# A change to a kernel

A Trainium2 kernel in Tile for eight cores. Each change is traced through the code before it is run; then its result is given, and at the end why.

## The inputs

From the reference program:

~~~python
kernel_name = 'mk_xattn_ffn_d1_seqx_r4_8d5bec'
~~~

The reference program's inputs, by name, type and shape, before any split over the cores:

~~~text
x: bfloat16 [64, 128, 256]
ctx_768: bfloat16 [64, 128, 192]
L0_xattn_Wq: bfloat16 [256, 1024]
L0_xattn_Wk: bfloat16 [192, 1024]
L0_xattn_Wv: bfloat16 [192, 1024]
L0_xattn_Wo: bfloat16 [1024, 256]
L0_xattn_bo: bfloat16 [256]
L0_xattn_q_down: bfloat16 [256, 32]
L0_xattn_q_up: bfloat16 [32, 1024]
L0_xattn_q_alpha: bfloat16 [1]
L0_xattn_k_down: bfloat16 [192, 32]
L0_xattn_k_up: bfloat16 [32, 1024]
L0_xattn_k_alpha: bfloat16 [1]
L0_xattn_v_down: bfloat16 [192, 32]
L0_xattn_v_up: bfloat16 [32, 1024]
L0_xattn_v_alpha: bfloat16 [1]
L0_xattn_o_down: bfloat16 [1024, 32]
L0_xattn_o_up: bfloat16 [32, 256]
L0_xattn_o_alpha: bfloat16 [1]
L0_xattn_Wk_ipa: bfloat16 [192, 1024]
L0_xattn_Wv_ipa: bfloat16 [192, 1024]
L0_ffn_w1: bfloat16 [1024, 256]
L0_ffn_conv_w: bfloat16 [1024, 1, 3]
L0_ffn_conv_b: bfloat16 [1024]
L0_ffn_w2: bfloat16 [256, 1024]
~~~

## The kernel

This version passes the check below.

~~~python
from contextlib import ExitStack
import concourse.bass as bass
import concourse.tile as tile
from concourse import mybir
from concourse.libnrt import PhysicalAddress
from concourse.kernels.custom_comms.operand import get_peer_info
F32 = mybir.dt.float32
BF = mybir.dt.bfloat16
FP16 = mybir.dt.float16
ALU = mybir.AluOpType
ACTF = mybir.ActivationFunctionType
AX = mybir.AxisListType
ET = mybir.EngineType
MAGIC = 12582912.0
SHIFT = 48.0
RANKS = 8
NODE = 128
def input_shard_spec():
    s = (("core_a", "core_b", "hbm"), None, None)
    return {"x": s, "ctx_768": s}
def _routes():
    phys_of = {PhysicalAddress.from_phys(p).to_logical(): p for p in range(NODE)}
    return phys_of
class Plan:
    def __init__(self):
        self.steps = {}
    def add(self, name, fn):
        self.steps[name] = fn
    def play(self, order, warm):
        todo = dict(self.steps)
        for name in order.split():
            if name.startswith("+"):
                warm(int(name[1:]))
            else:
                todo.pop(name)()
        assert not todo, todo
ORDER = """
ln0 ctx0 +2 fqa ctxL0 +1 fq10 lnz0 v001 k12 v100 v101 v011 ln1 k13 v111 fq11 k11 qa0 v010 zT0 D ctx1 qb0 k01 fq01 ikv1 ctxL1 ikv0 k02 k00 fq00 k03
v000 w11 x10 q03 lnz1 q00 q10 q12 x11 w13 zT1 q01 w15 q13 q11 w17 s0 k10 v110 w16 q02 foa s2 pv0 s1 fo6 fo0 pv1 s3 fo4 vw0 pv2 s4 ips0 t00 pv3 s5 fo2
ipn0 pv4 t01 s6 ipt0 vw2 s7 k20 k23 q23 k22 v201 v200 w10 q21 k21 w12 vw4 v210 pv5 vw6 q22 vwd q20 pv6 t10 s8 ips2 pv7 s9 ips1 v211 pv8 s10 t11 ipn1
s11 wo_0 ipn2 v310 v300 qa1 k30 k33 wo0 q32 c10 q30 v301 ipt1 ipt2 k32 wo_2 c20 w14 wo1 c30 k31 q33 q31 v311 tr0 ips3 pv9 cv00 c11 t20 pv10 s12 cv01
c21 wo_4 ipn3 s13 mxa0 pv11 ipt3 cv02 c31 t21 s14 pv12 cv03 wo2 tr1 mx0 pv13 s15 qb1 cv10 tr30 t30 cv11 c12 bc0 wo_6 cv12 mxa1 c13 w20 c22 vq0 pv14
w21 cv13 c32 pv15 mm0_ +3 tr2 +2 cv20 mx1 c23 gd tr31 mm0 cv21 c33 bc1 gs t31 mxa2 cv22 vq1 tr3 wo_7 cv23 c14 cv30 c24 mx2 mm1_ tr32 cv31 c34 mm1 bc2
+1 tr4 vq2 mxa3 +6 cv40 mx3 tr33 mm2_ cv41 mxa4 mm2 bc3 mx4 vq3 +4 tr34 +1 mm3 bc4 vq4 +4 mm4
"""
def kernel(tc, ins, outs):
    nc = tc.nc
    x, ctx = ins["x"], ins["ctx_768"]
    A = {k[len("L0_xattn_"):]: v for k, v in ins.items() if k.startswith("L0_xattn_")}
    w1, conv_w, conv_b, w2 = (ins["L0_ffn_" + n] for n in ("w1", "conv_w", "conv_b", "w2"))
    out_v = outs[0][:, :, :].rearrange("(r b) q d -> q r b d", r=RANKS)
    with (
        tc.tile_pool(name="const", bufs=1) as cp,
        tc.tile_pool(name="small", bufs=3) as sp,
        tc.tile_pool(name="work", bufs=2) as wp,
        tc.tile_pool(name="dram", bufs=1, space=bass.MemoryType.DRAM) as dp,
        tc.tile_pool(name="psA", bufs=2, space=bass.MemoryType.PSUM) as pa,
        tc.tile_pool(name="psB", bufs=4, space=bass.MemoryType.PSUM) as pb,
    ):
        early = ExitStack()
        ep = early.enter_context(tc.tile_pool(name="early", bufs=1))
        def const(shape, dt, name):
            return cp.tile(shape, dt, name=name)
        def scratch(shape, dt, name, tag=None):
            return ep.tile(shape, dt, name=name, tag=tag or name)
        x_sb = const([128, 8, 256], BF, "x_sb")
        c_sb = scratch([128, 8, 192], BF, "c_sb")
        wq_sb = scratch([128, 2, 1024], BF, "wq_sb")
        qd = scratch([128, 2, 32], BF, "qd")
        qu = scratch([32, 1024], BF, "qu")
        alq = const([32, 1], BF, "alq")
        alkv = const([128, 1], BF, "alkv")
        kvd1 = const([128, 128], BF, "kvd1")
        kvd2 = const([64, 128], BF, "kvd2")
        wk1 = const([128, 1024], BF, "wk1")
        wk2 = const([128, 1024], BF, "wk2")
        wv1 = const([128, 1024], BF, "wv1")
        wv2 = const([128, 1024], BF, "wv2")
        wki1 = scratch([128, 1024], BF, "wki1")
        wki2 = scratch([64, 1024], BF, "wki2")
        wvi1 = scratch([128, 1024], BF, "wvi1")
        wvi2 = scratch([64, 1024], BF, "wvi2")
        wo_sb = scratch([128, 8, 256], BF, "wo_sb")
        od = scratch([128, 8, 32], BF, "od")
        ou = scratch([32, 256], BF, "ou")
        alo = const([32, 1], BF, "alo")
        bo_b = const([128, 256], BF, "bo_b")
        w1_sb = scratch([128, 8, 256], BF, "w1_sb")
        w2_sb = scratch([128, 2, 1024], BF, "w2_sb")
        cw = const([128, 8, 3], BF, "cw")
        cb = const([128, 8], BF, "cb")
        ld = nc.sync.dma_start
        la = nc.scalar.dma_start
        ctx_v = ctx[:, :, :].rearrange("b q d -> q b d")
        x_v = x[:, :, :].rearrange("b q d -> q b d")
        lg = nc.gpsimd.dma_start
        ident = const([128, 128], BF, "ident")
        nc.gpsimd.memset(ident[:], 0.0)
        nc.gpsimd.affine_select(out=ident[:], in_=ident[:], compare_op=ALU.not_equal, fill=1.0,
                                base=0, pattern=[[-1, 128]], channel_multiplier=1)
        ld(out=c_sb[:, 0:4], in_=ctx_v[:, 0:4])
        la(out=x_sb[:, 0:4], in_=x_v[:, 0:4])
        for i, n in enumerate(("k", "v")):
            c0 = 64 + 32 * i
            ld(out=kvd1[:, c0:c0 + 32], in_=A[n + "_down"][0:128, :])
            la(out=kvd2[:, c0:c0 + 32], in_=A[n + "_down"][128:192, :])
        la(out=wk1[:], in_=A["Wk"][0:128, :])
        ld(out=wk2[0:64], in_=A["Wk"][128:192, :])
        ld(out=qd[:], in_=A["q_down"][:, :].rearrange("(k p) r -> p k r", p=128))
        la(out=qu[:], in_=A["q_up"][:, :])
        for i, n in enumerate(("k", "v")):
            c0 = 64 + 32 * i
            lg(out=alkv[c0:c0 + 32, :], in_=A[n + "_alpha"][:].partition_broadcast(32))
        lg(out=alq[:], in_=A["q_alpha"][:].partition_broadcast(32))
        la(out=wk2[64:96], in_=A["k_up"][:, :])
        ld(out=wq_sb[:], in_=A["Wq"][:, :].rearrange("(k p) n -> p k n", p=128))
        ld(out=wv1[:], in_=A["Wv"][0:128, :])
        ld(out=wv2[0:64], in_=A["Wv"][128:192, :])
        lg(out=wv2[96:128], in_=A["v_up"][:, :])
        ld(out=c_sb[:, 4:8], in_=ctx_v[:, 4:8])
        ld(out=x_sb[:, 4:8], in_=x_v[:, 4:8])
        ld(out=w1_sb[:], in_=w1[:, :].rearrange("(j p) d -> p j d", p=128))
        ld(out=wki1[:], in_=A["Wk_ipa"][0:128, :])
        ld(out=wki2[:], in_=A["Wk_ipa"][128:192, :])
        ld(out=wvi1[:], in_=A["Wv_ipa"][0:128, :])
        ld(out=wvi2[:], in_=A["Wv_ipa"][128:192, :])
        ld(out=wo_sb[:], in_=A["Wo"][:, :].rearrange("(t p) n -> p t n", p=128))
        ld(out=od[:], in_=A["o_down"][:, :].rearrange("(t p) r -> p t r", p=128))
        ld(out=ou[:], in_=A["o_up"][:, :])
        ld(out=alo[:], in_=A["o_alpha"][:].partition_broadcast(32))
        ld(out=bo_b[:], in_=A["bo"][:].partition_broadcast(128))
        ld(out=cw[:], in_=conv_w[:, :, :].rearrange("(j p) o k -> p j (o k)", p=128))
        ld(out=cb[:], in_=conv_b[:].rearrange("(j p) -> p j", p=128))
        ld(out=w2_sb[:], in_=w2[:, :].rearrange("(k p) n -> p k n", p=128))
        ones = const([128, 128], BF, "ones")
        onesf = const([128, 128], F32, "onesf")
        nhalf = const([128, 8], F32, "nhalf")
        nshift = const([128, 1], F32, "nshift")
        warm = const([128, 512], BF, "warm")
        nc.vector.memset(warm[:].bitcast(mybir.dt.uint32), 0)
        def keep_warm(n):
            p = pb.tile([128, 512], F32, name="pwarm", tag="B") if n else None
            for _ in range(n):
                nc.tensor.matmul(p[:], lhsT=warm[:, 0:128], rhs=warm[:], start=True, stop=True)
        nc.vector.memset(kvd1[:, 0:64], 0.0)
        nc.vector.memset(kvd2[:, 0:64], 0.0)
        nc.vector.memset(nhalf[:], -0.5)
        nc.vector.memset(nshift[:], -SHIFT)
        zT = const([128, 2, 1024], BF, "zT")
        cT1 = const([128, 8, 128], BF, "cT1")
        cT2 = const([128, 8, 128], BF, "cT2")
        cI1 = const([128, 8, 4], BF, "cI1")
        cI2 = const([64, 8, 4], BF, "cI2")
        V = const([128, 2, 2, 16, 65], BF, "V")
        Kbd = const([128, 8, 8, 8], BF, "Kbd")
        Vb = const([128, 8, 8, 8], BF, "Vb")
        VW = const([128, 4, 256], BF, "VW")
        PiT = const([128, 8, 128], BF, "PiT")
        x1 = const([128, 8, 256], F32, "x1")
        xqT = const([128, 2, 8, 130], BF, "xqT")
        res = const([128, 8, 256], BF, "res")
        ril = const([128, 8, 2, 2, 4], F32, "ril")
        vw_d = dp.tile([8, 8, 8, 256], BF, name="vw_d")
        nc.vector.memset(cT1[:, :, 124:128], 0.0)
        nc.vector.memset(cT2[0:64, :, 124:128], 0.0)
        nc.vector.memset(wk2[96:128], 0.0)
        nc.vector.memset(wv2[64:96], 0.0)
        vone = V[:, :, :, :, 64:65].rearrange("p s b h o -> p (s b) (h o)")
        nc.gpsimd.memset(vone, 1.0)
        nc.gpsimd.affine_select(out=vone, in_=vone, compare_op=ALU.is_ge, fill=0.0, base=123,
                                pattern=[[0, 4], [0, 16]], channel_multiplier=-1)
        nc.gpsimd.memset(Kbd[:].bitcast(mybir.dt.uint32), 0)
        nc.gpsimd.memset(Vb[:].bitcast(mybir.dt.uint32), 0)
        nc.gpsimd.memset(PiT[:].bitcast(mybir.dt.uint32), 0)
        nc.gpsimd.memset(xqT[:, :, :, 0:1], 0.0)
        nc.gpsimd.memset(xqT[:, :, :, 129:130], 0.0)
        nc.gpsimd.memset(ones[:], 1.0)
        nc.gpsimd.memset(onesf[:], 1.0)
        st1 = const([128, 8, 6], F32, "st1")
        mv1 = const([128, 8, 2], F32, "mv1")
        ve1 = const([128, 8], F32, "ve1")
        rs1 = const([128, 8], F32, "rs1")
        def ln1(g):
            bs = range(4 * g, 4 * g + 4)
            sl = slice(4 * g, 4 * g + 4)
            for b in bs:
                nc.vector.bn_stats(out=st1[:, b], in_=x_sb[:, b])
                nc.vector.bn_aggr(out=mv1[:, b], in_=st1[:, b])
            nc.vector.tensor_scalar_add(ve1[:, sl], mv1[:, sl, 1], 1e-5)
            nc.gpsimd.tensor_tensor(out=rs1[:, sl], in0=ve1[:, sl], in1=nhalf[:, sl], op=ALU.pow)
        zs = {}
        def ln1z(g):
            bs = range(4 * g, 4 * g + 4)
            z = wp.tile([128, 4, 256], BF, name="z")
            for i, b in enumerate(bs):
                nc.vector.tensor_scalar(out=z[:, i], in0=x_sb[:, b], scalar1=mv1[:, b, 0:1],
                                        scalar2=rs1[:, b:b + 1], op0=ALU.subtract, op1=ALU.mult)
            zs[g] = z
        def ln1t(g):
            z = zs[g]
            pt = pb.tile([128, 2, 4, 128], BF, name="pt", tag="B")
            for i in range(4):
                for k in range(2):
                    nc.tensor.transpose(pt[:, k, i, :], z[:, i, k * 128:(k + 1) * 128], ident[:])
            nc.vector.tensor_copy(zT[:, :, g * 512:(g + 1) * 512], pt[:].rearrange("p k b q -> p k (b q)"))
        def ctxT(g):
            sl = slice(4 * g, 4 * g + 4)
            pc = pb.tile([128, 2, 4, 128], BF, name="pc", tag="B")
            for i in range(4):
                b = 4 * g + i
                nc.tensor.transpose(pc[:, 0, i, :], c_sb[:, b, 0:128], ident[:])
                nc.tensor.transpose(pc[0:64, 1, i, :], c_sb[:, b, 128:192], ident[:])
            nc.vector.tensor_copy(cT1[:, sl, 0:124], pc[:, 0, :, 0:124])
            nc.scalar.copy(cT2[0:64, sl, 0:124], pc[0:64, 1, :, 0:124])
            nc.scalar.copy(cI1[:, sl, :], pc[:, 0, :, 124:128])
            nc.scalar.copy(cI2[:, sl, :], pc[0:64, 1, :, 124:128])
        def ctxL(g):
            sl = slice(4 * g, 4 * g + 4)
            pl = pb.tile([128, 512], F32, name="pl", tag="B")
            nc.tensor.matmul(pl[:], lhsT=kvd1[:], rhs=cT1[:, sl, :], start=True, stop=False)
            nc.tensor.matmul(pl[:], lhsT=kvd2[:], rhs=cT2[0:64, sl, :], start=False, stop=True)
            nc.vector.tensor_scalar(out=cT2[64:128, sl, :], in0=pl[64:128].rearrange("p (b q) -> p b q", b=4),
                                    scalar1=alkv[64:128, :], scalar2=1.0 / 32, op0=ALU.mult, op1=ALU.mult)
        wqe = const([128, 2, 1024], BF, "wqe")
        qdT = scratch([32, 256], BF, "qdT")
        def foldq_a():
            p = pb.tile([32, 256], BF, name="p_qd", tag="B")
            for k in range(2):
                nc.tensor.transpose(p[:, k * 128:(k + 1) * 128], qd[:, k, :], ident[:])
            nc.vector.tensor_scalar(out=qdT[:], in0=p[:], scalar1=alq[:], scalar2=1.0 / 32, op0=ALU.mult, op1=ALU.mult)
        def foldq_b(hf, k):
            pq = pb.tile([128, 512], F32, name="pq", tag="B")
            cs = slice(hf * 512, hf * 512 + 512)
            nc.tensor.matmul(pq[:], lhsT=qdT[:, k * 128:(k + 1) * 128], rhs=qu[:, cs], start=True, stop=False)
            nc.tensor.matmul(pq[:], lhsT=ident[:], rhs=wq_sb[:, k, cs], start=False, stop=True)
            (nc.vector.tensor_copy if k else nc.scalar.copy)(wqe[:, k, cs], pq[:])
        woe = const([128, 8, 256], BF, "woe")
        odT = scratch([32, 1024], BF, "odT")
        def foldo_a():
            p = pb.tile([32, 1024], BF, name="p_od", tag="B")
            for t in range(8):
                nc.tensor.transpose(p[:, t * 128:(t + 1) * 128], od[:, t, :], ident[:])
            nc.vector.tensor_scalar(out=odT[:], in0=p[:], scalar1=alo[:], scalar2=1.0 / 32, op0=ALU.mult, op1=ALU.mult)
        def foldo_b(t):
            pq = pb.tile([128, 2, 256], F32, name="po", tag="B")
            for i in range(2):
                nc.tensor.matmul(pq[:, i], lhsT=odT[:, (t + i) * 128:(t + i + 1) * 128], rhs=ou[:], start=True, stop=False)
                nc.tensor.matmul(pq[:, i], lhsT=ident[:], rhs=wo_sb[:, t + i], start=False, stop=True)
            nc.scalar.copy(woe[:, t:t + 2], pq[:])
        qks = {}
        def proj(g):
            ts = slice(g * 256, (g + 1) * 256)
            sl = slice(2 * g, 2 * g + 2)
            if g not in qks:
                qks[g] = (wp.tile([128, 8, 256], BF, name="qT"), wp.tile([128, 8, 256], BF, name="kT"))
            qT, kT = qks[g]
            def pk(tt):
                p = pb.tile([128, 2, 256], F32, name="pjk", tag="B")
                for i in range(2):
                    cs = slice((2 * tt + i) * 128, (2 * tt + i + 1) * 128)
                    nc.tensor.matmul(p[:, i], lhsT=wk1[:, cs], rhs=cT1[:, sl, :], start=True, stop=False)
                    nc.tensor.matmul(p[:, i], lhsT=wk2[:, cs], rhs=cT2[:, sl, :], start=False, stop=True)
                nc.vector.tensor_copy(kT[:, 2 * tt:2 * tt + 2], p[:])
            def pq(tt):
                p = pb.tile([128, 2, 256], F32, name="pjq", tag="B")
                for i in range(2):
                    cs = slice((2 * tt + i) * 128, (2 * tt + i + 1) * 128)
                    for k in range(2):
                        nc.tensor.matmul(p[:, i], lhsT=wqe[:, k, cs], rhs=zT[:, k, ts], start=k == 0, stop=k == 1)
                nc.scalar.copy(qT[:, 2 * tt:2 * tt + 2], p[:])
            def pv(i, hf):
                b = 2 * g + i
                cs = slice(hf * 512, hf * 512 + 512)
                p = pb.tile([128, 512], F32, name="pjv", tag="B")
                nc.tensor.matmul(p[:], lhsT=cT1[:, b, :], rhs=wv1[:, cs], start=True, stop=False)
                nc.tensor.matmul(p[:], lhsT=cT2[:, b, :], rhs=wv2[:, cs], start=False, stop=True)
                dst = V[:, g % 2, i, hf * 8:hf * 8 + 8, 0:64]
                (nc.scalar.copy if hf else nc.vector.tensor_copy)(dst, p[:].rearrange("p (h d) -> p h d", d=64))
            return pk, pq, pv
        def ipa_kv(which):
            w_1, w_2, dst = ((wki1, wki2, Kbd), (wvi1, wvi2, Vb))[which]
            p = pb.tile([128, 8, 8, 4], F32, name="pki", tag="B")
            for t in range(8):
                cs = slice(t * 128, (t + 1) * 128)
                nc.tensor.matmul(p[:, t], lhsT=w_1[:, cs], rhs=cI1[:], start=True, stop=False)
                nc.tensor.matmul(p[:, t], lhsT=w_2[:, cs], rhs=cI2[:], start=False, stop=True)
            nc.vector.tensor_copy(dst[0:64, :, :, 0:4], p[0:64])
            nc.vector.tensor_copy(dst[64:128, :, :, 4:8], p[64:128])
        vwt = {}
        def ipa_vw(t):
            if t == 0:
                vwt[0] = scratch([64, 8, 256], BF, "vws", "tmp4")
            vws = vwt[0]
            p = pb.tile([64, 2, 256], F32, name="pvw", tag="B")
            for i in range(2):
                nc.tensor.matmul(p[:, i], lhsT=Vb[:, t + i].rearrange("p b c -> p (b c)"), rhs=woe[:, t + i, :], start=True, stop=True)
            nc.scalar.copy(vws[:, t:t + 2], p[:])
        def vw_dma():
            vws = vwt[0]
            for b in range(8):
                (ld if b % 2 else la)(out=vw_d[b].rearrange("t c n -> c t n"), in_=vws[b * 8:(b + 1) * 8])
            vsrc = vw_d[:].rearrange("(g r) t c n -> r (t c) g n", r=2)
            for r in range(2):
                (ld if r else la)(out=VW[64 * r:64 * r + 64], in_=vsrc[r])
        pis = {}
        def ipa_s(g):
            qT = qks[g][0]
            p = pb.tile([128, 2, 8, 8], F32, name="psi", tag="B")
            for i in range(2):
                for t in range(8):
                    nc.tensor.matmul(p[:, i, t], lhsT=qT[:, t, i * 128:(i + 1) * 128], rhs=Kbd[:, t, 2 * g + i, :], start=True, stop=True)
            s4 = p[:].rearrange("p b t (h j) -> p (b t h) j", j=4)
            mx = sp.tile([128, 32], F32, name="imx")
            nc.vector.tensor_reduce(out=mx[:], in_=s4, axis=AX.X, op=ALU.max)
            sd = wp.tile([128, 32, 4], F32, name="isd")
            nc.vector.tensor_tensor(out=sd[:], in0=s4, in1=mx[:].unsqueeze(2).to_broadcast([128, 32, 4]), op=ALU.subtract)
            pe = wp.tile([128, 32, 4], F32, name="ipe")
            pis[g] = pe
            nc.scalar.activation(pe[:], sd[:], ACTF.Exp, scale=0.125)
        def ipa_n(g):
            pe = pis[g]
            sm = sp.tile([128, 32], F32, name="ism")
            nc.vector.tensor_reduce(out=sm[:], in_=pe[:], axis=AX.X, op=ALU.add)
            nc.vector.reciprocal(sm[:], sm[:])
            pi = wp.tile([128, 128], BF, name="ipi")
            nc.gpsimd.tensor_tensor(out=pi[:].rearrange("p (h j) -> p h j", j=4), in0=pe[:],
                                    in1=sm[:].unsqueeze(2).to_broadcast([128, 32, 4]), op=ALU.mult)
            pis[g] = pi
        def ipa_t(g):
            pi = pis[g]
            pt = pb.tile([128, 128], BF, name="pit", tag="B")
            nc.tensor.transpose(pt[:], pi[:], ident[:])
            for r in range(2):
                nc.vector.tensor_copy(PiT[64 * r:64 * r + 64, 2 * g + r, :], pt[64 * r:64 * r + 64])
        ots = {}
        def attn(g, safe=False):
            ons, ps = {}, {}
            def s_step(i, hf):
                qT, kT = qks[g]
                bs = slice(i * 128, (i + 1) * 128)
                st = pa.tile([128, 2, 4, 128], F32, name="st", tag="A")
                for ii in range(4):
                    t = hf * 4 + ii
                    for r in range(2):
                        rs = slice(64 * r, 64 * r + 64)
                        a, c = (qT, kT) if safe else (kT, qT)
                        nc.tensor.matmul(st[:, r, ii], lhsT=a[rs, t, bs], rhs=c[rs, t, bs], start=True, stop=True)
                P = wp.tile([128, 2, 4, 128], BF, name="P", bufs=3)
                ps[i, hf] = P
                if safe:
                    s8 = st[:].rearrange("p r i k -> p (r i) k")[:, :, 0:124]
                    m8 = sp.tile([128, 8], F32, name="m8")
                    nc.vector.tensor_reduce(out=m8[:], in_=s8, axis=AX.X, op=ALU.max)
                    sd = fp.tile([128, 8, 124], F32, name="sd8")
                    nc.vector.tensor_tensor(out=sd[:], in0=s8, in1=m8[:].unsqueeze(2).to_broadcast([128, 8, 124]), op=ALU.subtract)
                    Pn = fp.tile([128, 8, 128], BF, name="Pn")
                    nc.vector.memset(Pn[:, :, 124:128], 0.0)
                    nc.scalar.activation(Pn[:, :, 0:124], sd[:], ACTF.Exp, scale=0.125)
                    pt = pb.tile([128, 8, 128], BF, name="ptp", tag="B")
                    for h in range(8):
                        nc.tensor.transpose(pt[:, h], Pn[:, h], ident[:])
                    nc.vector.tensor_copy(P[:].rearrange("p r i q -> p (r i) q"), pt[:])
                else:
                    nc.scalar.activation(P[:], st[:], ACTF.Exp, bias=nshift[:], scale=0.125)
            def pv_step(i, hf):
                b = 2 * g + i
                P = ps[i, hf]
                if hf == 0:
                    ons[i] = wp.tile([128, 8, 2, 64], BF, name="On")
                On = ons[i]
                for q2 in range(2):
                    o = pb.tile([128, 2, 2, 65], F32, name="o", tag="B")
                    for r in range(2):
                        for ii in range(2):
                            t = hf * 4 + q2 * 2 + ii
                            nc.tensor.matmul(o[:, r, ii], lhsT=P[:, r, q2 * 2 + ii, :], rhs=V[:, g % 2, i, 2 * t + r, :], start=True, stop=True)
                    ri = ril[:, b, hf, :, 2 * q2:2 * q2 + 2]
                    nc.vector.reciprocal(ri, o[:, :, :, 64])
                    t0 = hf * 4 + q2 * 2
                    nc.vector.tensor_tensor(out=On[:, t0:t0 + 2].rearrange("p i r d -> p r i d"), in0=o[:, :, :, 0:64],
                                            in1=ri.unsqueeze(3).to_broadcast([128, 2, 2, 64]), op=ALU.mult)
            def t_step(i):
                On = ons[i]
                ot = pb.tile([128, 8, 128], BF, name="ot", tag="B")
                for t in range(8):
                    nc.tensor.transpose(ot[:, t], On[:, t].rearrange("p r d -> p (r d)"), ident[:])
                if i == 0:
                    ots[g] = wp.tile([128, 2, 8, 128], BF, name="OT")
                nc.scalar.copy(ots[g][:, i], ot[:])
            return s_step, pv_step, t_step
        ws1 = const([128, 1], F32, "ws1")
        ws2 = const([128, 1], F32, "ws2")
        W1 = const([128, 2, 8, 3, 128], BF, "W1")
        W2 = const([128, 8, 256], BF, "W2")
        qwp = {}
        def quant_a(src, key):
            part = const([128, 1], F32, "wpart%d" % key)
            qwp[key] = part
            flat = src[:].rearrange("p a b -> p (a b)")
            lt = scratch([128, 2048], BF, "wlt", "tmp4")
            nc.scalar.activation(lt[:], flat, ACTF.Abs, accum_out=part[:])
        def quant_b(src, dst, ws, key):
            part = qwp[key]
            flat = src[:].rearrange("p a b -> p (a b)")
            lt = scratch([128, 2048], BF, "wlt", "tmp4")
            p = pb.tile([128, 1], F32, name="pw", tag="B")
            nc.tensor.matmul(p[:], lhsT=onesf[:], rhs=part[:], start=True, stop=True)
            nc.vector.tensor_scalar(out=ws[:], in0=p[:], scalar1=1.0 / 262144, scalar2=1e-5, op0=ALU.mult, op1=ALU.max)
            th = sp.tile([128, 2], F32, name="wth")
            nc.vector.tensor_scalar(out=th[:, 0:1], in0=ws[:], scalar1=0.5, scalar2=None, op0=ALU.mult)
            nc.vector.tensor_scalar(out=th[:, 1:2], in0=ws[:], scalar1=-0.5, scalar2=None, op0=ALU.mult)
            nc.vector.tensor_scalar(out=lt[:], in0=flat, scalar1=th[:, 1:2], scalar2=None, op0=ALU.is_lt)
            gt = dst[:].rearrange("p a b -> p (a b)")
            nc.vector.tensor_scalar(out=gt, in0=flat, scalar1=th[:, 0:1], scalar2=None, op0=ALU.is_gt)
            nc.gpsimd.tensor_tensor(out=gt, in0=gt, in1=lt[:], op=ALU.subtract)
        D = scratch([128, 24, 128], BF, "D")
        def build_D():
            nc.gpsimd.tensor_tensor(out=D[:], in0=ident[:].unsqueeze(1).to_broadcast([128, 24, 128]),
                                    in1=cw[:].rearrange("p j k -> p (j k)").unsqueeze(2).to_broadcast([128, 24, 128]), op=ALU.mult)
        w1q = scratch([128, 8, 256], BF, "w1q")
        w2q = scratch([128, 2, 1024], BF, "w2q")
        def w1_step(j):
            for k in range(2):
                p = pb.tile([128, 3, 128], F32, name="pw1", tag="B")
                nc.tensor.matmul(p[:], lhsT=w1q[:, j, k * 128:(k + 1) * 128], rhs=D[:, 3 * j:3 * j + 3, :], start=True, stop=True)
                nc.scalar.copy(W1[:, k, j], p[:])
        def w2_step(jj):
            p = pb.tile([128, 4, 2, 128], BF, name="pw2", tag="B")
            for i in range(4):
                j = jj * 4 + i
                for k in range(2):
                    nc.tensor.transpose(p[:, i, k], w2q[:, k, j * 128:(j + 1) * 128], ident[:])
            nc.scalar.copy(W2[:, jj * 4:jj * 4 + 4], p[:].rearrange("p i k m -> p i (k m)"))
        st2 = const([128, 8, 6], F32, "st2")
        mv2 = const([128, 8, 2], F32, "mv2")
        sc2 = const([128, 8, 8], F32, "sc2")
        def f1(lo, n):
            bs = range(lo, lo + n)
            sl = slice(lo, lo + n)
            ve, rs, nb, am, s1, dq = (sc2[:, i, sl] for i in range(6))
            hold = {}
            def wo(i):
                b = lo + i
                if i == 0:
                    hold["y"] = pb.tile([128, n, 256], F32, name="py", tag="B")
                y = hold["y"]
                for t in range(8):
                    nc.tensor.matmul(y[:, i], lhsT=ots[b // 2][:, b % 2, t, :], rhs=woe[:, t, :], start=t == 0, stop=False)
                nc.tensor.matmul(y[:, i], lhsT=PiT[:, b, :], rhs=VW[:, b // 2, :], start=False, stop=True)
            def c1():
                y = hold["y"]
                nc.vector.tensor_tensor(out=x1[:, sl], in0=y[:], in1=x1[:, sl], op=ALU.add)
                for b in bs:
                    nc.vector.bn_stats(out=st2[:, b], in_=x1[:, b])
                    nc.vector.bn_aggr(out=mv2[:, b], in_=st2[:, b])
                nc.vector.tensor_scalar_add(ve, mv2[:, sl, 1], 1e-5)
                nc.gpsimd.tensor_tensor(out=rs, in0=ve, in1=nhalf[:, sl], op=ALU.pow)
            def c2():
                nc.vector.scalar_tensor_tensor(out=nb, in0=mv2[:, sl, 0], scalar=-1.0, in1=rs, op0=ALU.mult, op1=ALU.mult)
                z2 = wp.tile([128, n, 256], F32, name="z2")
                for i, b in enumerate(bs):
                    nc.scalar.activation(z2[:, i], x1[:, b], ACTF.Identity, bias=nb[:, i:i + 1], scale=rs[:, i:i + 1])
                hold["z2"] = z2
            def c3():
                z2 = hold["z2"]
                nc.vector.tensor_reduce(out=am, in_=z2[:], axis=AX.X, op=ALU.max, apply_absolute_value=True)
                nc.vector.tensor_scalar(out=am, in0=am, scalar1=1e-5, scalar2=None, op0=ALU.max)
                nc.vector.reciprocal(s1, am)
                nc.vector.tensor_scalar(out=s1, in0=s1, scalar1=127.0, scalar2=None, op0=ALU.mult)
                nc.vector.tensor_scalar(out=dq, in0=am, scalar1=ws1[:], scalar2=1.0 / 127, op0=ALU.mult, op1=ALU.mult)
                xq = wp.tile([128, n, 256], BF, name="xq")
                for i in range(n):
                    nc.vector.tensor_scalar(out=z2[:, i], in0=z2[:, i], scalar1=s1[:, i:i + 1], scalar2=MAGIC, op0=ALU.mult, op1=ALU.add)
                    nc.vector.tensor_scalar(out=xq[:, i], in0=z2[:, i], scalar1=MAGIC, scalar2=dq[:, i:i + 1], op0=ALU.subtract, op1=ALU.mult)
                hold["xq"] = xq
            def tr():
                xq = hold["xq"]
                pt = pb.tile([128, 2, n, 128], BF, name="ptx", tag="B")
                for i in range(n):
                    for k in range(2):
                        nc.tensor.transpose(pt[:, k, i, :], xq[:, i, k * 128:(k + 1) * 128], ident[:])
                nc.scalar.copy(xqT[:, :, sl, 1:129], pt[:])
            return wo, c1, c2, c3, tr
        yvs = {}
        def f2(lo, n):
            sl = slice(lo, lo + n)
            jn = 4 // n
            def conv(jj):
                if jj == 0:
                    yvs[lo] = wp.tile([128, 8, n * 128], BF, name="yv")
                yv = yvs[lo]
                h = pb.tile([128, jn, n * 128], F32, name="ph", tag="B")
                for i in range(jn):
                    m = 0
                    for k in range(2):
                        for tap in range(3):
                            nc.tensor.matmul(h[:, i], lhsT=W1[:, k, jj * jn + i, tap, :], rhs=xqT[:, k, sl, tap:tap + 128], start=m == 0, stop=m == 5)
                            m += 1
                for i in range(jn):
                    j = jj * jn + i
                    nc.scalar.activation(yv[:, j], h[:, i], ACTF.Silu, bias=cb[:, j:j + 1])
            return conv
        def f3(lo, n):
            w = n * 128
            sl = slice(lo, lo + n)
            s2, d2 = sc2[:, 6, sl], sc2[:, 7, sl]
            hold = {}
            def mx(part):
                yv = yvs[lo]
                if part == 0:
                    hold["m4"] = wp.tile([128, 4, w], BF, name="m4")
                m4 = hold["m4"]
                ay = wp.tile([128, 4, w], BF, name="ay")
                ys = yv[:, 4 * part:4 * part + 4]
                nc.vector.tensor_scalar(out=ay[:].bitcast(mybir.dt.uint16), in0=ys.bitcast(mybir.dt.uint16), scalar1=0x7FFF,
                                        scalar2=None, op0=ALU.bitwise_and)
                nc.vector.tensor_tensor(out=m4[:, 2 * part:2 * part + 2], in0=ay[:, 0:2], in1=ay[:, 2:4], op=ALU.max)
                if part:
                    nc.vector.tensor_tensor(out=m4[:, 0:2], in0=m4[:, 0:2], in1=m4[:, 2:4], op=ALU.max)
                    nc.vector.tensor_tensor(out=m4[:, 0], in0=m4[:, 0], in1=m4[:, 1], op=ALU.max)
            def tr():
                m4 = hold["m4"]
                pm = pb.tile([128, n, 128], BF, name="pm", tag="B")
                for i in range(n):
                    nc.tensor.transpose(pm[:, i], m4[:, 0, i * 128:(i + 1) * 128], ident[:])
                nc.vector.tensor_reduce(out=s2, in_=pm[:], axis=AX.X, op=ALU.max, apply_absolute_value=True)
                nc.vector.tensor_scalar(out=s2, in0=s2, scalar1=1e-5, scalar2=1.0 / 127, op0=ALU.max, op1=ALU.mult)
                s2b = sp.tile([128, n], BF, name="s2b")
                with nc.allow_low_precision("the same rounded scale is used to quantize and to dequantize"):
                    nc.vector.reciprocal(s2b[:], s2)
                dg = wp.tile([128, n, 128], BF, name="dg")
                nc.vector.tensor_tensor(out=dg[:], in0=ident[:].unsqueeze(1).to_broadcast([128, n, 128]),
                                        in1=s2b[:].unsqueeze(2).to_broadcast([128, n, 128]), op=ALU.mult)
                nc.vector.reciprocal(d2, s2b[:])
                nc.vector.tensor_scalar(out=d2, in0=d2, scalar1=ws2[:], scalar2=None, op0=ALU.mult)
                hold["dg"] = dg
            def bc():
                dg = hold["dg"]
                psb = pb.tile([128, w], F32, name="psb", tag="B")
                nc.tensor.matmul(psb[:], lhsT=ones[:], rhs=dg[:], start=True, stop=True)
                sb = wp.tile([128, w], BF, name="sb")
                nc.scalar.copy(sb[:], psb[:])
                hold["sb"] = sb
            def vq():
                yv, sb = yvs[lo], hold["sb"]
                v = wp.tile([128, 8, w], FP16, name="v", bufs=1)
                nc.vector.tensor_tensor(out=v[:], in0=yv[:], in1=sb[:].unsqueeze(1).to_broadcast([128, 8, w]), op=ALU.mult)
                nq = wp.tile([128, 8, w], BF, name="nq")
                nc.vector.tensor_scalar(out=nq[:], in0=v[:], scalar1=MAGIC, scalar2=MAGIC, op0=ALU.add, op1=ALU.subtract)
                hold["nq"] = nq
            def mm(i):
                nq = hold["nq"]
                b = lo + i
                p = pb.tile([128, 256], F32, name="pf", tag="B")
                for j in range(8):
                    nc.tensor.matmul(p[:], lhsT=nq[:, j, i * 128:(i + 1) * 128], rhs=W2[:, j, :], start=j == 0, stop=j == 7)
                nc.vector.scalar_tensor_tensor(out=res[:, b], in0=p[:], scalar=d2[:, i:i + 1], in1=x1[:, b], op0=ALU.mult, op1=ALU.add)
            return mx, tr, bc, vq, mm
        def x1_init(h):
            for b in (2 * h, 2 * h + 1):
                nc.gpsimd.tensor_tensor(out=x1[:, 2 * b:2 * b + 2], in0=x_sb[:, 2 * b:2 * b + 2],
                                        in1=bo_b[:].unsqueeze(1).to_broadcast([128, 2, 256]), op=ALU.add)
        mine = cp.tile([128, 1], F32, name="mine")
        every = cp.tile([128, 8, 1], F32, name="every")
        flag = cp.tile([128, 1], mybir.dt.int32, name="flag")
        def guard():
            rl = ril[:].rearrange("p b h r i -> p (b h r i)")
            lim = cp.tile([128, 2], F32, name="lim")
            okp = cp.tile([128, 1], F32, name="okp")
            nc.vector.tensor_reduce(out=lim[:, 0:1], in_=rl, axis=AX.X, op=ALU.max)
            nc.vector.tensor_reduce(out=lim[:, 1:2], in_=rl, axis=AX.X, op=ALU.min)
            nc.vector.tensor_scalar(out=okp[:], in0=lim[:, 0:1], scalar1=1e30, scalar2=None, op0=ALU.is_le)
            nc.vector.scalar_tensor_tensor(out=okp[:], in0=lim[:, 1:2], scalar=1e-30, in1=okp[:], op0=ALU.is_ge, op1=ALU.mult)
            return okp
        def guard_sum(okp):
            p = pb.tile([128, 1], F32, name="pok", tag="B")
            nc.tensor.matmul(p[:], lhsT=onesf[:], rhs=okp[:], start=True, stop=True)
            nc.vector.tensor_scalar(out=mine[:], in0=p[:], scalar1=127.5, scalar2=None, op0=ALU.is_lt)
        plan = Plan()
        def add(prio, name, fn, path, deps=(), slot=None, at=0.0):
            plan.add(name, fn)
        with tc.manual_schedule(engines={ET.PE, ET.Activation, ET.DVE, ET.Pool}):
            keep_warm(9)
            B1, A1 = ("B", 1), ("A", 1)
            for h in range(2):
                p0 = 0 if h == 0 else 15
                at = 4.3 if h == 0 else 9.5
                add(p0, f"ctx{h}", lambda h=h: ctxT(h), [("P", 0.8), ("D", 0.33), ("A|", 0.6)], slot=B1, at=at)
                add(p0, f"ctxL{h}", lambda h=h: ctxL(h), [("P", 0.55), ("D", 0.66)], [f"ctx{h}"], B1)
                add(p0 + 1, f"ln{h}", lambda h=h: ln1(h), [("D", 1.8), ("G", 1.0)], at=at)
                add(p0 + 1, f"lnz{h}", lambda h=h: ln1z(h), [("D", 1.05)], [f"ln{h}"])
                add(p0 + 1, f"zT{h}", lambda h=h: ln1t(h), [("P", 0.55), ("D", 0.6)], [f"lnz{h}"], B1)
            add(1, "fqa", foldq_a, [("P", 0.2), ("D", 0.26)], [], B1, at=6.0)
            fq = []
            for hf in range(2):
                for k in range(2):
                    n = f"fq{hf}{k}"
                    fq.append(n)
                    add(2 + hf, n, lambda hf=hf, k=k: foldq_b(hf, k), [("P", 0.6), ("D" if k else "A", 0.55)], ["fqa"], B1, at=8.0)
            for which in range(2):
                add(12 + which, f"ikv{which}", lambda w=which: ipa_kv(w), [("P", 2.0), ("D", 0.5)], ["ctx0", "ctx1"], B1, at=10.0)
            add(16, "foa", foldo_a, [("P", 0.4), ("D", 0.5)], [], B1, at=13.0)
            fo = []
            for t in range(0, 8, 2):
                fo.append(f"fo{t}")
                add(17, f"fo{t}", lambda t=t: foldo_b(t), [("P", 0.95), ("A", 0.48)], ["foa"], B1)
            vw = []
            for t in range(0, 8, 2):
                vw.append(f"vw{t}")
                add(18, f"vw{t}", lambda t=t: ipa_vw(t), [("P", 0.27), ("A", 0.48)], [f"fo{t}", "ikv1", "qb0"] + ([f"vw{t - 2}"] if t else []), B1)
            add(18, "vwd", vw_dma, [("V", 6.5)], vw)
            add(11, "qa0", lambda: quant_a(w1_sb, 0), [("A", 1.9)], [], at=13.0)
            add(13, "qb0", lambda: quant_b(w1_sb, w1q, ws1, 0), [("P", 0.2), ("D", 1.8), ("G", 4.1)], ["qa0"], B1)
            w1s = []
            for j in range(8):
                w1s.append(f"w1{j}")
                add(22, f"w1{j}", lambda j=j: w1_step(j), [("P", 0.4), ("A", 0.74)], ["qb0", "D"], ("B", 2), at=16.0)
            add(23, "qa1", lambda: quant_a(w2_sb, 1), [("A", 1.9)], ["vwd"], at=18.0)
            add(24, "qb1", lambda: quant_b(w2_sb, w2q, ws2, 1), [("P", 0.1), ("D", 1.5), ("G", 4.1)], ["qa1", "vwd"] + w1s, B1)
            w2s = []
            for jj in range(2):
                w2s.append(f"w2{jj}")
                add(30, f"w2{jj}", lambda jj=jj: w2_step(jj), [("P", 0.6), ("A", 0.9)], ["qb1"], B1)
            def A_prio(g):
                return 5 + 20 * g
            def F_prio(g):
                return 5 + 20 * (g + 1.6)
            for g in range(4):
                ap = A_prio(g)
                h = g // 2
                pk, pq, pv = (None,) * 3
                free = [f"t{g - 2}1", f"ips{g - 2}"] if g > 1 else []
                def mk(kind, *a, g=g):
                    return lambda: proj(g)[kind](*a)
                qn, kn, vn = [], [], []
                for tt in range(4):
                    kn.append(f"k{g}{tt}")
                    qn.append(f"q{g}{tt}")
                    add(ap, kn[-1], mk(0, tt), [("P", 0.54), ("D", 0.6)], [f"ctxL{h}"] + free, B1)
                    add(ap, qn[-1], mk(1, tt), [("P", 0.54), ("A", 0.48)], [f"zT{h}"] + fq[:2 if tt < 2 else 4] + free, B1)
                for i in range(2):
                    for hf in range(2):
                        vn.append(f"v{g}{i}{hf}")
                        add(ap + 1, vn[-1], mk(2, i, hf), [("P", 0.54), ("A" if hf else "D", 0.55)], [f"ctxL{h}"] + free, B1)
                s_step, pv_step, t_step = attn(g)
                u = 0
                for i in range(2):
                    for hf in range(2):
                        q2 = [x for tt in (2 * hf, 2 * hf + 1) for x in (kn[tt], qn[tt])]
                        gu = 4 * g + 2 * i + hf
                        fr = [f"pv{gu - 3}"] if gu >= 3 else []
                        add(ap + 2, f"s{gu}", lambda i=i, hf=hf, f=s_step: f(i, hf), [("P", 0.32), ("A", 1.0)], q2 + fr, A1)
                        fr = [f"t{(gu // 2 - 2) // 2}{(gu // 2 - 2) % 2}"] if hf == 0 and gu >= 4 else []
                        prev = [f"pv{gu - 1}"] if gu else []
                        add(ap + 2, f"pv{gu}", lambda i=i, hf=hf, f=pv_step: f(i, hf), [("P", 0.32), ("D", 1.1)], [f"s{gu}", f"v{g}{i}{hf}"] + fr + prev, ("B", 2))
                    fr = [f"wo{g - 2}"] if g > 1 else []
                    add(ap + 2, f"t{g}{i}", lambda i=i, f=t_step: f(i), [("P", 0.5), ("A", 0.9)], [f"pv{4 * g + 2 * i + 1}"] + ([f"t{g}0"] if i else []) + fr, B1)
                add(ap + 3, f"ips{g}", lambda g=g: ipa_s(g), [("P", 0.6), ("D", 0.55), ("A", 0.2)], qn + ["ikv0"] + ([f"ipt{g - 2}"] if g > 1 else []), B1)
                add(ap + 3, f"ipn{g}", lambda g=g: ipa_n(g), [("D", 0.6), ("G", 0.4)], [f"ips{g}"])
                add(ap + 3, f"ipt{g}", lambda g=g: ipa_t(g), [("P", 0.08), ("D", 0.3)], [f"ipn{g}"], B1)
            hold_ok = {}
            def g0():
                hold_ok[0] = guard()
            add(200, "gd", g0, [("D", 0.7)], ["pv15"])
            add(200, "gs", lambda: guard_sum(hold_ok[0]), [("P", 0.1), ("D", 0.1)], ["gd"], B1)
            units = [(0, 2), (2, 2), (4, 2), (6, 1), (7, 1)]
            ends = []
            for u, (lo, n) in enumerate(units):
                g = lo // 2
                fp_ = F_prio(u if u < 4 else 4)
                wo, c1, c2, c3, tr = f1(lo, n)
                conv = f2(lo, n)
                mx, tr3, bc, vq, mm = f3(lo, n)
                for i in range(n):
                    nm = f"wo{g}" if i == n - 1 and lo < 6 else f"wo_{lo + i}"
                    add(fp_, nm, lambda i=i, f=wo: f(i), [("P", 1.2)], [f"t{g}{(lo + i) % 2}", f"ipt{g}", "vwd"] + fo + ([f"wo_{lo}"] if i else []), B1 if i == 0 else None, at=32.0)
                last = nm
                add(fp_, f"c1{u}", c1, [("D", 0.4 + 0.8 * n), ("G", 0.4 + 0.12 * n)], [last, f"x1{lo // 4}"])
                add(fp_, f"c2{u}", c2, [("D", 0.08), ("A", 0.5 * n)], [f"c1{u}"])
                add(fp_, f"c3{u}", c3, [("D", 0.75 + 0.93 * n)], [f"c2{u}", "qb0"])
                add(fp_, f"tr{u}", tr, [("P", 0.13 * n), ("A", 0.25 * n)], [f"c3{u}"], B1)
                nj = 8 // (4 // n)
                cn = []
                for jj in range(nj):
                    cn.append(f"cv{u}{jj}")
                    fr = [f"vq{u - 2}"] if u > 1 else []
                    add(fp_ + 1, cn[-1], lambda jj=jj, f=conv: f(jj), [("P", 1.6), ("A", 0.72 if n == 2 else 1.0)],
                        [f"tr{u}"] + w1s + fr + ([cn[-2]] if jj else []), B1)
                add(fp_ + 2, f"mxa{u}", lambda f=mx: f(0), [("D", 0.1 + 0.3 * n)], cn[:nj // 2] + ([f"tr3{u - 2}"] if u > 1 else []))
                add(fp_ + 2, f"mx{u}", lambda f=mx: f(1), [("D", 0.2 + 0.5 * n)], cn + [f"mxa{u}"])
                add(fp_ + 2, f"tr3{u}", tr3, [("P", 0.08 * n), ("D", 1.0 + 0.2 * n)], [f"mx{u}"], B1)
                add(fp_ + 2, f"bc{u}", bc, [("P", 0.07 * n), ("A", 0.15 * n)], [f"tr3{u}"], B1)
                add(fp_ + 2, f"vq{u}", vq, [("D", 0.9 * n)], [f"bc{u}"] + ([f"mm{u - 2}"] if u > 1 else []))
                for i in range(n):
                    nm = f"mm{u}" if i == n - 1 else f"mm{u}_"
                    add(fp_ + 2, nm, lambda i=i, f=mm: f(i), [("P", 1.05), ("D", 0.4)], [f"vq{u}"] + w2s + ([f"mm{u}_"] if i else []), B1)
            add(14, "D", build_D, [("G", 5.3)], ["ln0", "ln1"], at=13.0)
            for h in range(2):
                add(40, f"x1{h}", lambda h=h: x1_init(h), [("G", 2.3)], ["D", "qb0"], at=14.0)
            plan.play(ORDER, keep_warm)
        early.close()
        late = ExitStack()
        fp = late.enter_context(tc.tile_pool(name="late", bufs=1, reuse_waits="tile"))
        recv = fp.tile([128, 7, 8, 256], BF, name="recv")
        phys_of = _routes()
        def gather(chunks, flags):
            sems = len(chunks) + (1 if flags else 0)
            shared = [recv[:]] + ([every[:]] if flags else [])
            with tc.collective(replica_groups=[list(range(RANKS))], shared_outs=shared, sems=sems) as cc:
                if flags:
                    cc.remote_dma_broadcast_einops(every[:], mine[:], remote_sem=cc.sems[-1], repeat="R p f -> S p R f")
                    cc.wait_inc(cc.sems[-1], 16, acquire=[every[:]])
                for ci, (lo, hi) in enumerate(chunks):
                    for arm in tc.SwitchCoreId([ET.Pool, ET.SP], n=NODE):
                        rank = arm.logical % RANKS
                        base = arm.logical - rank
                        root = PhysicalAddress.from_phys(phys_of[base])
                        if rank:
                            pi = get_peer_info(arm.pa, root)
                            cc.remote_dma(recv[:, rank - 1, lo:hi, :], res[:, lo:hi, :], remote_sem=cc.sems[ci],
                                          pid=pi.peer_pid, routing_id=pi.peer_routing_id, dma_engine_mask=pi.peer_dma_mask)
                        else:
                            nc.sync.dma_start(out=out_v[:, 0, lo:hi], in_=res[:, lo:hi])
                            total = 0
                            for r in range(1, RANKS):
                                src = PhysicalAddress.from_phys(phys_of[base + r])
                                total += get_peer_info(src, root).peer_dma_mask.bit_count()
                            if ci == 0:
                                cc.wait_entry_barrier(synchronizes=[recv[:]])
                            cc.wait_inc(cc.sems[ci], total, acquire=[recv[:]])
                            for i in range(lo, hi):
                                nc.sync.dma_start(out=out_v[:, 1:8, i], in_=recv[:, :, i])
        gather([(0, 4), (4, 6), (6, 7), (7, 8)], True)
        with nc.allow_low_precision("0 or 1"):
            nc.vector.tensor_reduce(out=flag[:], in_=every[:, :, 0], axis=AX.X, op=ALU.max)
        unsafe = nc.values_load(flag[0:1, 0:1], min_val=0, max_val=1)
        with tc.If(unsafe > 0):
            for h in range(2):
                x1_init(h)
            qks.clear()
            for g in range(4):
                pk, pq, pv = proj(g)
                for tt in range(4):
                    pk(tt)
                    pq(tt)
                for i in range(2):
                    for hf in range(2):
                        pv(i, hf)
                s_step, pv_step, t_step = attn(g, safe=True)
                for i in range(2):
                    for hf in range(2):
                        s_step(i, hf)
                        pv_step(i, hf)
                    t_step(i)
                wo, c1, c2, c3, tr = f1(2 * g, 2)
                wo(0)
                wo(1)
                for f in (c1, c2, c3, tr):
                    f()
                conv = f2(2 * g, 2)
                for jj in range(4):
                    conv(jj)
                mx, tr3, bc, vq, mm = f3(2 * g, 2)
                mx(0)
                mx(1)
                for f in (tr3, bc, vq):
                    f()
                mm(0)
                mm(1)
            gather([(0, 8)], False)
        late.close()
~~~

## The check

Each version is built for the chip and then run in the instruction-level simulator with its race detector on. The run must end, and the outputs must be finite and agree with the reference within bounds. A version can fail by a data race, a semaphore race, a deadlock, NaN or inf, wrong values, a read of memory that it has not written, or a refusal by the build. The simulator fills memory that was never written with NaN and refuses most reads of bytes that still belong to an earlier tile. Tile gives a tile its slot at its first write; tiles of one tag take their slots in the order in which the code first writes them, while other ready work may be reordered; a deadlock over slots is found when the kernel is built. The race detector takes semaphore waits and drains, with what follows from them, as order. Queue order serves between TensorE's matmuls and transposes, except in the row-tile case below; on another engine it does not order a compute instruction's write after an earlier compute instruction's read, whatever the distance. It also counts as data races, when nothing orders them, two engines on one PSUM bank and 32-partition quadrant, reads included; two matmuls from different row tiles of one tiling mode into one bank and quadrant; and two Pool instructions in which different Q7 cores both read or both write the same 16 partitions, the cores being counted from each operand's start partition. A wait on an engine's compute instruction covers its earlier compute instructions. Most reads of SBUF or PSUM bytes last written under another tensor's name are refused, padding included.

## Change 1, to the kernel above

~~~diff
--- before.py
+++ after.py
@@ -12,7 +12,8 @@
 AX = mybir.AxisListType
 ET = mybir.EngineType
 MAGIC = 12582912.0
-SHIFT = 48.0
+SHIFT = 60.0
+PAD = 2.0 ** -30
 RANKS = 8
 NODE = 128
 def input_shard_spec():
@@ -35,13 +36,13 @@
                 todo.pop(name)()
         assert not todo, todo
 ORDER = """
-ln0 ctx0 +2 fqa ctxL0 +1 fq10 lnz0 v001 k12 v100 v101 v011 ln1 k13 v111 fq11 k11 qa0 v010 zT0 D ctx1 qb0 k01 fq01 ikv1 ctxL1 ikv0 k02 k00 fq00 k03
-v000 w11 x10 q03 lnz1 q00 q10 q12 x11 w13 zT1 q01 w15 q13 q11 w17 s0 k10 v110 w16 q02 foa s2 pv0 s1 fo6 fo0 pv1 s3 fo4 vw0 pv2 s4 ips0 t00 pv3 s5 fo2
-ipn0 pv4 t01 s6 ipt0 vw2 s7 k20 k23 q23 k22 v201 v200 w10 q21 k21 w12 vw4 v210 pv5 vw6 q22 vwd q20 pv6 t10 s8 ips2 pv7 s9 ips1 v211 pv8 s10 t11 ipn1
-s11 wo_0 ipn2 v310 v300 qa1 k30 k33 wo0 q32 c10 q30 v301 ipt1 ipt2 k32 wo_2 c20 w14 wo1 c30 k31 q33 q31 v311 tr0 ips3 pv9 cv00 c11 t20 pv10 s12 cv01
-c21 wo_4 ipn3 s13 mxa0 pv11 ipt3 cv02 c31 t21 s14 pv12 cv03 wo2 tr1 mx0 pv13 s15 qb1 cv10 tr30 t30 cv11 c12 bc0 wo_6 cv12 mxa1 c13 w20 c22 vq0 pv14
-w21 cv13 c32 pv15 mm0_ +3 tr2 +2 cv20 mx1 c23 gd tr31 mm0 cv21 c33 bc1 gs t31 mxa2 cv22 vq1 tr3 wo_7 cv23 c14 cv30 c24 mx2 mm1_ tr32 cv31 c34 mm1 bc2
-+1 tr4 vq2 mxa3 +6 cv40 mx3 tr33 mm2_ cv41 mxa4 mm2 bc3 mx4 vq3 +4 tr34 +1 mm3 bc4 vq4 +4 mm4
+ln0 ctx0 +2 fqa ctxL0 lnz0 +1 fq10 k02 fq00 zT0 fq01 fq11 k11 q00 q01 ln1 q02 v000 v010 qa0 k01 k03 q03 D qb0 v011 v001 ctx1 k00 v110 ctxL1 s0 ikv1
+pv0 s2 s1 ikv0 s3 x11 pv1 k10 ips0 t00 x10 k12 k13 q13 v111 ipn0 w11 q11 lnz1 q12 ipt0 q10 v101 pv2 s4 ips1 foa pv3 s5 fo4 fo0 ipn1 s6 fo6 vw0 fo2 t01
+w12 vw2 k22 w15 vw4 zT1 w16 vw6 k23 w17 vwd v100 k20 w10 q20 k21 w13 q21 q22 w14 q23 v200 pv4 v201 wo_0 qa1 pv5 s7 v210 v211 t10 qb1 s8 ips2 wo0 pv6
+ipt1 ipn2 +2 pv7 wo_2 s9 c10 pv8 w21 w20 s10 t11 c20 pv9 s11 ipt2 +2 t20 pv10 k31 wo1 pv11 k32 k33 t21 k30 q30 q31 c30 q32 q33 v300 v301 v310 tr0 s12
+v311 c11 cv00 pv12 s14 wo_4 c21 cv01 c31 s15 wo2 cv02 c12 tr1 ips3 s13 cv03 mxa0 c22 ipn3 cv10 mx0 ipt3 pv13 +2 tr30 cv11 t30 c32 bc0 cv12 wo_6 vq0
+cv13 c13 tr2 mm0_ pv14 cv20 c23 mxa1 mm0 pv15 cv21 c33 t31 cv22 mxa2 gd wo_7 mx1 cv23 c14 tr31 tr3 gs +4 bc1 c24 mx2 vq1 +3 tr32 +4 cv30 c34 bc2 mm1_
+tr4 cv31 mxa3 vq2 mm1 cv40 mx3 tr33 mm2_ cv41 mxa4 mm2 bc3 mx4 vq3 +4 tr34 +1 mm3 bc4 vq4 +4 mm4
 """
 def kernel(tc, ins, outs):
     nc = tc.nc
@@ -167,7 +168,7 @@
         nc.vector.memset(wv2[64:96], 0.0)
         vone = V[:, :, :, :, 64:65].rearrange("p s b h o -> p (s b) (h o)")
         nc.gpsimd.memset(vone, 1.0)
-        nc.gpsimd.affine_select(out=vone, in_=vone, compare_op=ALU.is_ge, fill=0.0, base=123,
+        nc.gpsimd.affine_select(out=vone, in_=vone, compare_op=ALU.is_ge, fill=PAD, base=123,
                                 pattern=[[0, 4], [0, 16]], channel_multiplier=-1)
         nc.gpsimd.memset(Kbd[:].bitcast(mybir.dt.uint32), 0)
         nc.gpsimd.memset(Vb[:].bitcast(mybir.dt.uint32), 0)
~~~

### Trace

1. The diff has four edits.
 - `SHIFT = 60.0` changes `nshift`, the Exp bias in `s_step`.
 - `PAD = 2.0 ** -30` is a new Python constant.
 - `ORDER` is rewritten. It touches tags A (2 slots), B (4), P (3), `v` (1), tmp4 (1), the two-slot `wp` tags (qT, kT, On, OT, z, z2, xq, yv, m4, ay, dg, sb, nq, isd, ipe, ipi), and constants V, PiT, xqT, W1, W2 and VW.
 - `fill=PAD` replaces 0.0 in the `affine_select` on V's 65th column, partitions 124-127. No shape, pool, bank width or semaphore count changes.

2. Shift. `nc.scalar.activation(P[:], st[:], ACTF.Exp, bias=nshift[:], scale=0.125)` gives exp(s/8-60). For scores near 0, each P is 8.7e-27, well inside bf16 range. The sum over 124 keys is about 1e-24, and its reciprocal is 1e24. The guard accepts reciprocals in [1e-30, 1e30]. A row whose log-sum falls below about -9 sets `mine`, and the `If(unsafe > 0)` branch recomputes the main attention with the row maximum. Large scores gain headroom. Relative precision of P does not depend on the shift while P stays in bf16's normal range. Closed by `okp`.

3. PAD. Does a nonzero denominator weight on four pad keys bias the result? `cT1` and `cT2` are zero at 124:128 (`ctxL` scales a projection of zeros), so kT is 0 there and P is exp(-60). The pad contribution is 4 * 9.3e-10 * 8.7e-27 = 3.3e-35. Against the smallest accepted sum, 1e-30, that is 3e-5 relative; against a sum of about 1e-24 it is about 3e-11. V's other 64 columns at those rows are zero. An all-underflow row now gives reciprocal 3e34, finite and above 1e30, so the guard still fires. In the safe path `Pn[:, :, 124:128]` is 0, so PAD adds nothing. 2^-30 is exact in bf16. The select keeps 123-p >= 0, so only p >= 124 is filled, on Pool in SBUF.

4. Does `assert not todo` hold, and is each name popped once? k, q and v for g 0..3 give 16 each; s0..s15 appear as 0,2,1,3,4..12,14,15,13; pv0..15 appear. w1 steps are w11,w12,w15,w16,w17,w10,w13,w14; then w21,w20. The four fq, four fo and four vw are present. t00..t31 total 8; the ips, ipn and ipt groups have four each. c1, c2, c3, tr, tr3, mxa, mx, bc and vq have five each. cv is 4+4+4+2+2; mm is mm0_,mm0,mm1_,mm1,mm2_,mm2,mm3,mm4. wo_0,wo0,wo_2,wo1,wo_4,wo2,wo_6,wo_7 are present, as are ln, lnz, zT, ctx, ctxL, ikv, x10, x11, D, qa, qb, foa, fqa, vwd, gd and gs. No repeat was found.

5. Producers, first section. `fq10` follows `fqa`. `k02` follows `ctxL0`. `q00 q01` read wqe columns 0:512, written by `fq00 fq01`; `q02` needs `fq10 fq11`; all precede. `k11` and `v110` use batches 2-3 of group 0. `s0` reads k00,k01,q00,q01; all precede. `ikv1` needs both ctx steps, and `ctx1` precedes.

6. s2 comes before s1. `ps[i, hf]` is keyed, so pv1 takes P of s1. P slots: s0, pv0 (frees), s2, s1, s3: three live. pv1 and pv2 precede s4, and pv3 precedes s5, so even strict rotation is satisfied. s4,s5,s6 are three live; pv4,pv5 precede s7; s8 makes s6,s7,s8; pv6,pv7 precede s9. Last: s12, pv12, s14, s15, s13 gives three live, then pv13,pv14,pv15. No P waits on a reader written later.

7. Are V halves overwritten early? `v200` writes V[:,0]; its last readers pv0..pv3 precede, pv3 in the second line. `v300` writes V[:,1]; pv4..pv7 precede. Reads follow writes: pv4 after v100, pv5 after v101, pv6 after v110, pv7 after v111, pv15 after v311.

8. qT/kT, two slots: `k22` claims g0's kT after s0..s3, and `q20` claims qT after s0..s3 and ips0. `k31` and `q30` follow s4..s7 and ips1. On: pv4 follows t00; pv6 follows t01; pv8 follows t10; pv10 follows t11; pv12 follows t20; pv14 follows t21. Each `On` hf==0 step precedes its hf==1 step, so `ons[i]` exists. OT: t20 follows wo_0 and wo0; t30 follows wo_2 and wo1.

9. tmp4, one slot: qa0, qb0, vw0..vw6, vwd, qa1, qb1. Each earlier tile's last access is written before the next claim. w20/w21 follow qb1; w11 follows qb0 and D. vw0,2,4,6 each follow their fo step; note fo2 precedes vw2.

10. B, four slots. Does holding y block others? y0 is claimed by wo_0 and read by c10; y1 by wo_2 before c10, read by c11. So two y tiles overlap, with two slots left for pv7, pv8 and the rest. Every other B user uses its tile only inside its own step, one at a time. Slots come from a free pool, so a held slot does not stop the rotation. The passing ORDER also held y0 across more than four B tiles, which strict rotation would have locked. The pinned engines' queues follow program order, and at each B claim some slot's last access is written earlier, so these waits point backwards.

11. IPA: ipe of g2 (ips2) follows ipn0; ipi of g2 follows ipt0. PiT reads: wo_0 after ipt0, wo_2 after ipt1, wo_4 after ipt2, wo_6 after ipt3. VW: vwd precedes wo_0.

12. FFN tail. yv: cv20 follows vq0, cv30 follows vq1, cv40 follows vq2. m4: mxa2 is issued before mx1, with m4 of units 1 and 2 live; unit 0 was freed by tr30. mxa3 follows tr31; mxa4 follows tr32. nq: vq2 follows mm0, vq3 follows mm1, vq4 follows mm2. z2: c22 follows c30; c23 follows c31; c24 follows c32. xq: c32 follows tr0, c33 follows tr1, c34 follows tr2. mxa3 needs only cv30, since jn is 4 and covers j 0..3. c10 follows x10, and c12 follows x11. ws1 precedes c30; ws2 (qb1) precedes tr30. gd follows pv15, so `ril` is complete; gs follows gd.

13. Races. Pool work still uses all 128 partitions from partition 0, so Q7 cores match. PSUM tiles remain one bank each and consumers are tracked by Tile. In y, `start` for the second batch clears only bits of the finished first group; in PSUM rules of the Trainium skill the data stays. The 64-row score matmuls are in different row tiles, r=0 and r=1 into `st[:, r]`: 4*128*4 = 2048 bytes, one bank each, unchanged.

14. Forecast: the riskiest point is the reorder across single- and two-slot tags, notably two y accumulators held while s2 precedes s1; it closes by c10/c11 and pv0 preceding the claims. PAD is closed by the guard bound 1e30. No fault was found, so a pass is expected.

Verdict before the run: it passes the check (chance of passing: 93 in 100).

### Result

The version passed the check.

## Why change 1 passed

A near version produced NaN or inf:

~~~text
concourse.bass_interp.WorkerFailure: Worker process crashed during simulation: 1 (exit code 1), 2 (exit code 1), 3 (exit code 1), 4 (exit code 1), 5 (exit code 1), 6 (exit code 1), 7 (exit code 1), 8 (exit code 1)
Worker 1 raised bass_rust.NonfiniteError: ril_201 has 32768 nonfinite elements, 100%
(The other workers' errors are in this exception's `raised`, and on stderr.)
~~~

From that version to this one (the hunks that bear on the fault; one other is left out):

~~~diff
--- before.py
+++ after.py
@@ -13,5 +13,6 @@
 ET = mybir.EngineType
 MAGIC = 12582912.0
-SHIFT = 400.0
+SHIFT = 60.0
+PAD = 2.0 ** -30
 RANKS = 8
 NODE = 128
@@ -168,5 +169,5 @@
         vone = V[:, :, :, :, 64:65].rearrange("p s b h o -> p (s b) (h o)")
         nc.gpsimd.memset(vone, 1.0)
-        nc.gpsimd.affine_select(out=vone, in_=vone, compare_op=ALU.is_ge, fill=0.0, base=123,
+        nc.gpsimd.affine_select(out=vone, in_=vone, compare_op=ALU.is_ge, fill=PAD, base=123,
                                 pattern=[[0, 4], [0, 16]], channel_multiplier=-1)
         nc.gpsimd.memset(Kbd[:].bitcast(mybir.dt.uint32), 0)
~~~

The reciprocal in `pv_step` could most easily have broken. `nc.vector.reciprocal(ri, o[:, :, :, 64])` divides by the sum of exp(s/8 − SHIFT), and the guard runs only afterwards, so a zero sum would put inf into `ril` before the safe branch could help.

With `SHIFT = 400.0`, exp(−400) is far below fp32's smallest subnormal (about 1.4e-45). For ordinary scores every P is 0, every sum is 0 and every reciprocal is inf. That fits `ril_201` being 100% nonfinite on worker 1; all eight workers exited with code 1, but the other seven errors are not printed. The printed 32768 matches the 128 · 2 · 2 · 64 elements of `ri.unsqueeze(3).to_broadcast([128, 2, 2, 64])`, the view of `ril` that the `tensor_tensor` after the reciprocal reads.

`SHIFT = 60.0` gives P near 8.8e-27 and a sum near 1.1e-24. `fill=PAD` adds a floor, because the four pad keys have score 0: 4 · 2^-30 · 8.8e-27 = 3.3e-35, a normal fp32. Even a row whose real keys all underflow gives a finite 3e34, above `1e30`, so the guard selects the safe path. `PAD` could not rescue a shift of 400, since exp(−400) times it is still 0.

The deciding rule is fp32 range, applied to the code; the message names the tensor. Shift 60 without `PAD`: not run.

On a chip. No chip run of this version is shown, and a pass in the simulator leaves that open.

The trace in hindsight. The forecast was right. Steps 2 and 3 decided it: the shifted sum is finite, and the pad floor keeps an underflowed row finite and flagged. Their 1e-24, 3.3e-35, 3e-5 and 3e34 recount correctly. Step 13 is false in "PSUM tiles remain one bank each": `st` is [128, 2, 4, 128] in F32, 4096 bytes, two banks. Its own later sum gives one bank per `r` half, so the row-tile conclusion stands, and 2 · 2 + 4 = 8 banks. Step 10 is wrong to place `pv7` and `pv8` between the two `y` claims and `c10`: `ORDER` has `pv7 wo_2 s9 c10 pv8`, so `pv7` is issued with one `y` held and `pv8` after `c10`. Nor does `s2` precede `s1` while two `y` tiles are held, as step 14 words it: both come before `wo_0`. Neither slip changes the verdict. The pass settles, for the build and simulator, step 10's doubt about two held `y` accumulators, where the trace relied on a free pool of slots.

To carry over. When a constant softmax shift changes, compute exp(−shift) and the smallest possible denominator in fp32 before the reciprocal. A guard that reads the reciprocal afterwards does not prevent inf, whereas a pad weight does so only if its own product with exp(−shift) stays large enough for its fp32 reciprocal to be finite.
